# A change to a kernel

A Trainium2 kernel in raw Bass. Each change is traced through the code before it is run; then its result is given, and at the end why.

## The inputs

The reference program's inputs, by name, type and shape:

~~~text
x: float32 [32, 64, 512]
ctx_4096: float32 [32, 64, 512]
mask_1x1xSxS2_ff0: float32 [1, 1, 64, 64]
g_xattn: float32 [1]
g_ffn: float32 [1]
L0_xattn_Wq: float32 [4096, 512]
L0_xattn_Wk: float32 [1024, 512]
L0_xattn_Wv: float32 [1024, 512]
L0_xattn_Wo: float32 [512, 4096]
L0_xattn_q_norm_w: float32 [128]
L0_xattn_k_norm_w: float32 [128]
L0_ffn_gate_w: float32 [16, 512]
L0_ffn_w_gate_up: float32 [16, 256, 512]
L0_ffn_w_down: float32 [16, 512, 128]
L0_ffn_shared_w_gate_up: float32 [1024, 512]
L0_ffn_shared_w_down: float32 [512, 512]
~~~

## The kernel

This version passes the check below. Parts that the changes do not touch are left out, as marked.

~~~python
from contextlib import ExitStack
import numpy as np
import concourse.bass as bass
from concourse import mybir
F32 = mybir.dt.float32
F32R = mybir.dt.float32r
BF16 = mybir.dt.bfloat16
I32 = mybir.dt.int32
U32 = mybir.dt.uint32
ALU = mybir.AluOpType
ACT = mybir.ActivationFunctionType
AX = mybir.AxisListType.X
P = 128
B, S, D = 32, 64, 512
T = B * S
KD = D // P
H, KVH, HD = 32, 8, 128
HG = H // KVH
NT = T // P
CT = 2 * P
NC = T // CT
CB = CT // S
STEPS = KVH * NC
E, EI = 16, 128
SI = 512
NB = (2 * T + E * (P - 1)) // P + 1
NBX = NB + 2
EPS = 1e-5
KV_PIECES = ((0, 1024), (1024, 2048), (2048, 4096), (4096, 6144), (6144, 8192))
def build(nc, x, ctxT, wk, wv, w_att, w_shd, mask, g_x, g_f, q_w, k_w, gate, w_gu, w_dn, out):
    kbuf = nc.dram_tensor("kbuf", [STEPS, P, CT], F32, kind="Internal").ap()
    vbuf = nc.dram_tensor("vbuf", [STEPS, P, CT], F32, kind="Internal").ap()
    h2buf = nc.dram_tensor("h2buf", [T, D], F32, kind="Internal").ap()
    ybuf = nc.dram_tensor("ybuf", [NB * P, D], F32, kind="Internal").ap()
    slotbuf = nc.dram_tensor("slotbuf", [NB * P, 1], I32, kind="Internal").ap()
# ... lines 36 to 39 left out
    with ExitStack() as ctx:
        def sb(name, shape, dt=F32, stack=ctx):
            return stack.enter_context(nc.sbuf_tensor(name, shape, dt))
        def sem(name):
            return ctx.enter_context(nc.semaphore(name))
# ... lines 45 to 60 left out
        acc = sb("acc", [P, NT, D])
        accf = acc[:].rearrange("p n d -> p (n d)")
        with ExitStack() as a:
            hT = sb("hT", [P, NC, 2, KD, CT], F32R, a)
        wgu = sb("wgu", [P, E, KD * 2 * EI])
        with ExitStack() as a:
            W = [[sb(f"w{p}{'hl'[q]}", [P, 4096], F32R, a) for q in range(2)] for p in range(2)]
# ... lines 68 to 137 left out
        nb3 = sb("nb3", [P, NT])
        graw = sb("graw", [P, KD * E])
        with ExitStack() as a:
            g_hl = sb("g_hl", [P, KD, P], F32R, a)
        with ExitStack() as a:
            xg = [sb(f"xg{q}", [P, D], F32, a) for q in range(2)]
# ... lines 144 to 151 left out
        PS = [ctx.enter_context(nc.psum_tensor(f"ps{q}", [P, 512], F32)) for q in range(8)]
        setup_in, ident_ok, pool_const, const_act, const_dve = (
            sem("setup_in"), sem("ident_ok"), sem("pool_const"), sem("const_act"), sem("const_dve"))
        ctx_in, x_in, k_stored, v_stored = sem("ctx_in"), sem("x_in"), sem("k_stored"), sem("v_stored")
        kvw_in = [sem(f"kvw_in{q}") for q in range(len(KV_PIECES))]
# ... lines 157 to 159 left out
        v_done, v_evac, kT_done, kT_evac = sem("v_done"), sem("v_evac"), sem("kT_done"), sem("kT_evac")
        ln_st, ln_mv, ln_var, ln_rt, h_done, hT_done, hT_hi, hT_lo = (
            sem("ln_st"), sem("ln_mv"), sem("ln_var"), sem("ln_rt"), sem("h_done"), sem("hT_done"),
            sem("hT_hi"), sem("hT_lo"))
        w0_in, w_hi, w_lo, acc_zero = sem("w0_in"), sem("w_hi"), sem("w_lo"), sem("acc_zero")
        wr_in, kt_in, vt_in = sem("wr_in"), sem("kt_in"), sem("vt_in")
        q_done, q_copy, q_sq, ss_done, q_var, q_rt = (
# ... lines 167 to 178 left out
        shd_in, shd_hi, shd_lo = sem("shd_in"), sem("shd_hi"), sem("shd_lo")
        g_in, g_hi_ok, g_lo_ok, lg_done, lg_evac, lgt_done = (
            sem("g_in"), sem("g_hi_ok"), sem("g_lo_ok"), sem("lg_done"), sem("lg_evac"), sem("lgt_done"))
        tri_ok, rank_out = sem("tri_ok"), sem("rank_out")
        rt_sub, rt_exp, rt_dve, rank_in, rank_done, slot_ok = (
# ... lines 184 to 200 left out
        def _(sp):
            for s in (v_stored, k_stored, *y_st, *h2_stored):
                sp.sem_inc(s, 16)
            sp.dma_start(craw[:], ctxT[0]).then_inc(ctx_in, 16)
            for z, (c0, c1) in enumerate(KV_PIECES):
                if z == 3:
                    sp.dma_start(xt[0][:], x[0]).then_inc(x_in, 16)
                src = (wk, wv)[c0 // 4096][:, c0 % 4096:c0 % 4096 + c1 - c0]
                sp.dma_start(accf[:, c0:c1], src).then_inc(kvw_in[z], 16)
            sp.dma_start(qkw[:, 0:1], q_w).then_inc(setup_in, 16)
            sp.dma_start(qkw[:, 1:2], k_w).then_inc(setup_in, 16)
            for j, g in enumerate((g_x, g_f)):
                sp.dma_start(gcol[:, j:j + 1], g.to_broadcast([P, 1])).then_inc(setup_in, 16)
            for j in range(2):
                sp.dma_start(maskb[j * S:(j + 1) * S, :], mask).then_inc(setup_in, 16)
            for n in range(NT):
                if n + 1 < NT:
                    if n >= 1:
                        sp.wait_ge(h_done, n)
                    sp.wait_ge(x_in, 16 * (n + 1))
                    sp.dma_start(xt[(n + 1) % 2][:], x[n + 1]).then_inc(x_in, 16)
                if n % 2 == 0:
                    c = n // 2 + 1
                    sp.wait_ge(ctx_hi, c)
                    sp.wait_ge(ctx_lo, c)
                    sp.dma_start(craw[:], ctxT[c % NC]).then_inc(ctx_in, 16)
                if n == 1:
                    sp.wait_ge(kvw_lo, 3)
                    sp.dma_start(accf[:, 0:4096].rearrange("p (s n) -> p s n", s=NC),
                                 w_att[0:NC].rearrange("s p n -> p s n")).then_inc(w0_in, 16)
                sp.wait_ge(v_evac, 2 * n + 4)
                sp.dma_start(v_st[n // 2, n % 2], vo[:].rearrange("p (g t) -> p g t", g=KVH)).then_inc(v_stored, 16)
                sp.wait_ge(kT_evac, 2 * n + 4)
                sp.dma_start(k_st[n // 2, n % 2], ko[:]).then_inc(k_stored, 16)
            sp.wait_ge(v_stored, 16 * NT + 16)
            sp.wait_ge(k_stored, 16 * NT + 16)
            sp.wait_ge(w_hi, 8)
            sp.wait_ge(w_lo, 8)
            sp.dma_start(kt[:].rearrange("p b t -> p (b t)"), kbuf[0]).then_inc(kt_in, 16)
            sp.dma_start(vt[:].rearrange("p b t -> p (b t)"), vbuf[0]).then_inc(vt_in, 16)
            sp.dma_start(graw[:], gate).then_inc(g_in, 16)
            def next_loads(i, x_tiles=None):
                sp.wait_ge(s_done, i + 1)
                sp.dma_start(kt[:].rearrange("p b t -> p (b t)"), kbuf[i + 1]).then_inc(kt_in, 16)
                sp.wait_ge(v_split, 2 * i + 2)
                sp.dma_start(vt[:].rearrange("p b t -> p (b t)"), vbuf[i + 1]).then_inc(vt_in, 16)
                if x_tiles is not None:
                    x_tiles()
                sp.wait_ge(w_hi, i + 8)
                sp.wait_ge(w_lo, i + 8)
                sp.dma_start(wraw[:], w_att[i + NC]).then_inc(wr_in, 16)
            with sp.Fori(0, STEPS - NC) as i:
                next_loads(i)
            next_loads(STEPS - NC)
            sp.dma_start(xt3[0][:], x[0]).then_inc(x3_in[0], 16)
            sp.dma_start(xt3[1][:], x[1]).then_inc(x3_in[1], 16)
            next_loads(STEPS - NC + 1)
            with sp.Fori(0, NC - 3) as t:
                def x_tiles():
                    for q in range(2):
                        sp.wait_ge(x1_done, 2 * t + 1 + q)
                        sp.dma_start(xt3[q][:], x[2 * t + 2 + q]).then_inc(x3_in[q], 16)
                next_loads(t + STEPS - NC + 2, x_tiles)
            sp.wait_ge(w_hi, STEPS + 7)
            sp.wait_ge(w_lo, STEPS + 7)
            sp.dma_start(wraw[:], w_att[STEPS - 1 + NC]).then_inc(wr_in, 16)
            sp.wait_ge(pT_done, STEPS)
            sp.dma_start(draw[:], w_shd).then_inc(shd_in, 16)
            sp.dma_start(slotbuf.rearrange("(p b) o -> p (b o)", p=P), zi[:]).then_inc(zero_st, 16)
            for n in range(2 * (NC - 2), NT):
                sp.wait_ge(x1_done, n - 1)
                sp.dma_start(xt3[n % 2][:], x[n]).then_inc(x3_in[n % 2], 16)
            for q in range(4):
                sp.wait_ge(h2_done, q + 1)
                sp.dma_start(h2_t[q], h2[q][:]).then_inc(h2_stored[q], 16)
            with sp.Fori(0, NT // 4 - 1) as m:
                for q in range(4):
                    sp.wait_ge(h2_act, 4 * m + q + 1)
# ... lines 279 to 284 left out
            def load_gate_up(c):
                sp.wait_ge(gu_done, 8 * c + 8)
                sp.dma_start(wgu[:, bass.ds(4 * c, 4), :],
                             w_gu[bass.ds(4 * c, 4)].rearrange("e p n -> p e n")).then_inc(wgu_in, 16)
            with sp.Fori(0, 3) as c:
                load_gate_up(c)
            sp.wait_ge(scat, 16 * 2 * NT)
            sp.dma_start(srow[:], slotbuf.rearrange("(b p) o -> b (p o)", p=P)).then_inc(srow_in, 16)
            load_gate_up(3)
            with sp.Fori(0, NB // 2) as bb:
                for q in range(2):
                    b = 2 * bb + q
                    sp.wait_ge(ye_ok, b + 3)
                    sp.dma_start(y_t[b], ye[q][:]).then_inc(y_st[q], 16)
            with sp.Fori(0, NT) as n:
                sp.wait_ge(add2, n + 1)
                sp.dma_start(out[n], acc[:, n, :]).then_inc(out_st, 16)
            sp.wait_ge(out_st, 16 * NT)
            sp.wait_ge(wdn_in, 16)
            sp.wait_ge(wgu_in, 64)
        @block.gpsimd
        def _(pool):
            pool.memset(mhalf[:], -0.5).then_inc(pool_const, 1)
            pool.memset(ident[:], 0.0).then_inc(ident_ok, 1)
            pool.wait_ge(ident_ok, 1)
            pool.affine_select(out=ident[:], in_=ident[:], compare_op=ALU.not_equal, fill=1.0, base=0,
                               pattern=[[-1, P]], channel_multiplier=1).then_inc(ident_ok, 1)
            pool.memset(zi[:], 0).then_inc(pool_const, 1)
            pool.memset(sidx[:], 0).then_inc(pool_const, 1)
            pool.memset(ones[:], 1.0).then_inc(pool_const, 1)
            pool.memset(onesb[:], 1.0).then_inc(pool_const, 1)
            pool.memset(tri[:], 1.0).then_inc(pool_const, 1)
            pool.wait_ge(pool_const, 6)
            pool.affine_select(out=tri[:], in_=tri[:], compare_op=ALU.is_gt, fill=0.0, base=0,
                               pattern=[[1, P]], channel_multiplier=-1).then_inc(pool_const, 1)
            pool.iota(iota_e[:], pattern=[[1, E]], base=0, channel_multiplier=0,
                      allow_small_or_imprecise_dtypes=True).then_inc(pool_const, 1)
            pool.iota(iota_b[:], pattern=[[1, NBX]], base=0, channel_multiplier=0,
                      allow_small_or_imprecise_dtypes=True).then_inc(pool_const, 1)
            pool.iota(tok[:], pattern=[[P, NT]], base=0, channel_multiplier=1).then_inc(pool_const, 1)
            pool.wait_ge(pool_const, 10)
            with pool.Fori(0, NT) as n:
                pool.wait_ge(ln_var, n + 1)
                pool.tensor_tensor(rs1[:], ve1[:], mhalf[:, 0:1], ALU.pow).then_inc(ln_rt, 1)
                pool.wait_ge(k_var, n + 1)
                pool.tensor_tensor(kr[:], kv_[:], mhalf[:, 0:KVH], ALU.pow).then_inc(k_rt, 1)
            pool.wait_ge(kvw_lo, len(KV_PIECES))
            pool.memset(accf[:, 4096:8192], 0.0).then_inc(acc_zero, 1)
            pool.wait_ge(w_hi, 8)
            pool.wait_ge(w_lo, 8)
            pool.wait_ge(v_stored, 16 * NT + 16)
            pool.wait_ge(k_stored, 16 * NT + 16)
            pool.memset(onec[:], 1.0).then_inc(acc_zero, 1)
            for t in (ah, al):
                pool.memset(t[:, 1].rearrange("p h b s -> p (h b s)").bitcast(F32), 0.0).then_inc(acc_zero, 1)
            pool.memset(accf[:, 0:4096], 0.0).then_inc(acc_zero, 1)
            def split_squares(j):
                flat = lambda t: t.rearrange("p b h s -> p (b h s)")
                part = [flat(sqb[:, z, 0]) for z in range(3)]
                pool.wait_ge(q_sq, 2 * j + 1)
                pool.wait_ge(sq_b1, 2 * j + 1)
                pool.tensor_tensor(flat(sq[:, 0]), flat(sq[:, 0]), part[0], ALU.subtract).then_inc(sq_pool, 1)
                pool.wait_ge(sq_pool, 3 * j + 1)
                pool.sem_inc(pool_mark, 1)
                pool.tensor_copy(part[1], flat(sq[:, 0])).then_inc(sq_pool, 1)
                pool.wait_ge(sq_pool, 3 * j + 2)
                pool.tensor_tensor(part[2], flat(sq[:, 0]), part[1], ALU.subtract).then_inc(sq_pool, 1)
            def inverse_root(j):
                pool.wait_ge(q_var, j + 1)
                pool.tensor_tensor(qr[:], qv[:], mhalf[:, 0:8], ALU.pow).then_inc(q_rt, 1)
            with pool.Fori(0, STEPS) as j:
                split_squares(j)
                inverse_root(j)
                pool.wait_ge(vt_in, 16 * j + 16)
                pool.wait_ge(pv_done, 2 * j + 2)
                pool.sem_inc(pool_mark, 1)
                pool.tensor_copy(vhl[0][:], vt[:]).then_inc(v_split, 1)
                pool.wait_ge(v_split, 2 * j + 1)
                pool.tensor_tensor(vhl[1][:], vt[:], vhl[0][:], ALU.subtract).then_inc(v_split, 1)
            for z in range(2):
                ts = slice(z * 8, z * 8 + 8)
                pool.wait_ge(var3, z + 1)
                pool.tensor_tensor(rs3[:, ts], ve3[:, ts], mhalf[:, 0:8], ALU.pow).then_inc(rt3, 1)
            pool.wait_ge(shd_hi, 1)
            pool.wait_ge(o_done, 2 * STEPS + 1)
            pool.tensor_tensor(W[1][0][:, 2048:4096], draw[:], W[1][0][:, 0:2048], ALU.subtract).then_inc(shd_lo, 1)
            pool.wait_ge(slot_ok, 1)
            pool.wait_ge(zero_st, 16)
            for s in range(2):
                for n in range(NT):
                    pool.indirect_dma_start(slotbuf, bass.IndirectOffsetOnAxis(sli[:, s, n:n + 1], 0),
                                            tok[:, n:n + 1], None).then_inc(scat, 16)
            pool.wait_ge(sidx_ok, 1)
            for q in range(4):
                pool.wait_ge(h2_stored[q], 16 * (NT // 4) + 16)
            with pool.Fori(0, NBX // 2) as m:
                for q in range(2):
                    b = 2 * m + q
                    pool.wait_ge(xgT_done, b + 1)
                    pool.tensor_copy(icur[q][:], sidx[:, bass.ds(b, 1)]).then_inc(ic_ok, 1)
                    pool.wait_ge(ic_ok, b + 1)
                    pool.sem_inc(pool_mark, 1)
                    pool.indirect_dma_start(xg[q][:], None, h2buf,
                                            bass.IndirectOffsetOnAxis(icur[q][:, 0:1], 0)).then_inc(xg_in[q], 16)
            pool.wait_ge(y_st[0], 16 * (NB // 2) + 16)
            pool.wait_ge(y_st[1], 16 * (NB // 2) + 16)
            for n in range(NT):
                if n >= 4:
                    pool.wait_ge(add2, n - 3)
                for s, (y, y_in) in enumerate(((y1, y1_in), (y2, y2_in))):
                    pool.indirect_dma_start(y[n % 4][:], None, ybuf,
                                            bass.IndirectOffsetOnAxis(sli[:, s, n:n + 1], 0)).then_inc(y_in[n % 4], 16)
        def pv_view(bp, b2):
            return PS[4 + b2][:, bp * 256:(bp + 1) * 256].rearrange("p (h s) -> p h s", s=S)
        def split_product(pe, dst, l_hi, l_lo, r_hi, r_lo, first, last):
            pe.matmul(dst, l_hi, r_lo, start=first, stop=False)
            pe.matmul(dst, l_lo, r_hi, start=False, stop=False)
            return pe.matmul(dst, l_hi, r_hi, start=False, stop=last)
        @block.tensor
        def _(pe):
# ... lines 405 to 408 left out
            def kv_half(j, cp, tt):
                for k in range(KD):
                    if j == 0 and k % 2 == 0:
                        pe.wait_ge(kvw_lo, k // 2 + 1)
                    w = slice((j % 2) * 2048 + k * 512, (j % 2) * 2048 + (k + 1) * 512)
                    ts = slice(tt * P, (tt + 1) * P)
                    mm = split_product(pe, PS[j][:], c_hi[cp][:, k, ts], c_lo[cp][:, k, ts],
                                       W[j // 2][0][:, w], W[j // 2][1][:, w], k == 0, k == KD - 1)
                return mm
            with pe.Fori(0, NC // 2) as m:
                for cp in range(2):
                    for tt in range(2):
# ... lines 421 to 444 left out
            def q_head(hp, h, chunk, w):
                for k in range(KD):
                    c0 = k * 512 + (2 * hp + h) * P
                    hc = [hT[:, bass.ds(chunk, 1), x_, k, :].rearrange("p a t -> p (a t)") for x_ in range(2)]
                    mm = split_product(pe, PS[hp][:, h * CT:(h + 1) * CT], w[0][:, c0:c0 + P],
                                       w[1][:, c0:c0 + P], hc[0], hc[1], k == 0, k == KD - 1)
                return mm
            def scores(j):
                pe.wait_ge(q_copy, 2 * j + 2)
                pe.wait_ge(kt_in, 16 * j + 16)
                for hp in range(2):
                    for b in range(CB):
                        for h in range(2):
                            mm = pe.matmul(PS[3][h * S:(h + 1) * S, (CB * hp + b) * S:(CB * hp + b + 1) * S],
                                           qs[:, hp, b, h], kt[:, b, :], start=True, stop=True)
                mm.then_inc(s_done, 1)
            def q_sums(j):
                pe.wait_ge(sq_pool, 3 * j + 3)
                pe.wait_ge(sq_b1, 2 * j + 2)
                pe.wait_ge(sq_b2, j + 1)
                pe.wait_ge(sq_b3, j + 1)
                for hp in range(2):
                    for b in range(CB):
                        for z in range(3):
                            mm = pe.matmul(PS[2][:, CB * hp + b:CB * hp + b + 1],
                                           sqb[:, z, hp, b].rearrange("p h s -> p (h s)"), onec[:],
                                           start=(z == 0), stop=(z == 2))
                mm.then_inc(ss_done, 1)
            def project_out(bp, w_o, heads):
                for h in heads:
                    c0 = 2048 + h * 512
                    lh, ll = (t[:, bp, h].rearrange("p b s -> p (b s)") for t in (ah, al))
                    mm = split_product(pe, PS[6 + bp][:], lh, ll, w_o[0][:, c0:c0 + 512],
                                       w_o[1][:, c0:c0 + 512], h == 0, h == HG - 1)
                if heads[-1] == HG - 1:
                    mm.then_inc(o_done, 1)
            def transpose_probs(i):
                for m in range(4):
                    if m % 2 == 0:
                        pe.wait_ge(p_ready, 2 * i + 1 + m // 2)
                    src = pb[:, CB * (m // 2) + 2 * (m % 2):CB * (m // 2) + 2 * (m % 2) + 2, :]
                    mm = pe.transpose(PS[2 + m % 2][:, m // 2 * P:(m // 2 + 1) * P], src.rearrange("p b s -> p (b s)"), ident[:])
                mm.then_inc(pT_done, 1)
# ... lines 488 to 501 left out
            def step(i, chunk_q, w_q, w_o, w_before, q_ready, o_ready):
                if q_ready is not None:
                    pe.wait_ge(w_lo, q_ready)
                pe.wait_ge(sq_b1, 2 * i + 1)
                q_head(0, 0, chunk_q, w_q)
# ... lines 507 to 516 left out
                project_out(1, w_before, (3,))
                pe.wait_ge(w_lo, o_ready)
                pe.wait_ge(a_hi, 4 * i + 6)
                pe.wait_ge(a_lo, 4 * i + 6)
                pe.wait_ge(acc_done, 2 * i + 2)
                project_out(0, w_o, (0, 1, 2, 3))
            pe.wait_ge(w_lo, 4)
            for hp in range(2):
                q_head(hp, 0, 0, W[0])
                q_head(hp, 1, 0, W[0]).then_inc(q_done, 1)
            scores(0)
            pe.wait_ge(acc_zero, 4)
            q_sums(0)
            def group(i0, p, last=False):
                step(i0, 1, W[p], W[p], W[1 - p], None, i0 + 8)
                with pe.Fori(0, NC - 2) as t:
                    step(i0 + 1 + t, t + 2, W[p], W[p], W[p], None, i0 + 8)
                if not last:
                    step(i0 + NC - 1, 0, W[1 - p], W[p], W[p], i0 + 12, i0 + 8)
            with pe.Fori(0, KVH // 2 - 1) as gg:
                for p in range(2):
                    group(2 * NC * gg + NC * p, p)
# ... lines 539 to 555 left out
            def transpose_h2(n):
                if n < 4:
                    pe.wait_ge(h2_done, n + 1)
                else:
                    pe.wait_ge(h2_act, n - 3)
                    pe.wait_ge(h2T_lo, n - 3)
                for k in range(KD):
                    mm = pe.transpose(PS[n % 4][:, k * P:(k + 1) * P], h2[n % 4][:, k * P:(k + 1) * P], ident[:])
                mm.then_inc(h2T_done, 1)
            for n in range(4):
                transpose_h2(n)
            for c in range(4):
# ... lines 568 to 574 left out
                for k in range(KD):
                    for x_ in (1, 0):
                        mm = pe.matmul(PS[4 + c][:], g_hl[:, k, :], hT[:, 2 * c:2 * c + 2, x_, k, :],
                                       start=(k == 0 and x_ == 1), stop=(k == KD - 1 and x_ == 0))
                mm.then_inc(lg_done, 1)
            def gate_up(c, it, halves=(0, 1)):
                if halves[0] == 0:
                    pe.wait_ge(act_f, 4 * c + it + 1)
                for u in halves:
                    for k in range(KD):
                        c0 = k * 2 * SI + u * SI + it * P
                        mm = split_product(pe, PS[2 * (it % 2) + u][:], W[0][0][:, c0:c0 + P],
                                           W[0][1][:, c0:c0 + P], hT[:, bass.ds(2 * c, 2), 0, k, :],
                                           hT[:, bass.ds(2 * c, 2), 1, k, :], k == 0, k == KD - 1)
                    mm.then_inc(gu_done, 1)
            def down(c, it):
                pe.wait_ge(act_lo, 4 * c + it + 1)
                for tl in range(4):
                    if it == 0:
                        pe.wait_ge(sh_done, 4 * c + tl + 1)
                    c0 = it * 512
                    mm = split_product(pe, PS[4 + tl][:], W[1][1][:, c0 + tl * P:c0 + (tl + 1) * P],
                                       W[1][1][:, 2048 + c0 + tl * P:2048 + c0 + (tl + 1) * P],
                                       W[1][0][:, c0:c0 + 512], W[1][0][:, 2048 + c0:2048 + c0 + 512],
                                       it == 0, it == 3)
                    if it == 3:
                        mm.then_inc(dn_done, 1)
            def shared(c):
                for it in range(3):
                    gate_up(c, it)
                down(c, 0)
                gate_up(c, 3)
                for it in range(1, 4):
                    down(c, it)
# ... lines 609 to 630 left out
            for it in range(4):
                down(0, it)
            with pe.Fori(1, 3) as c:
                shared(c)
            gate_up(3, 0)
# ... lines 636 to 640 left out
            def expert_T(b, q):
                pe.wait_ge(xg_in[q], 8 * (b - q) + 16)
                for k in range(KD):
                    mm = pe.transpose(PS[q][:, k * P:(k + 1) * P], xg[q][:, k * P:(k + 1) * P], ident[:])
                mm.then_inc(xgT_done, 1)
            def expert_gate_up(b, q, e, ks):
                for k in ks:
                    mm = pe.matmul(PS[2 + q][:, 0:2 * EI], xgT[q][:, k, :],
                                   wgu[:, bass.ds(e, 1), k * 2 * EI:(k + 1) * 2 * EI].rearrange("p a n -> p (a n)"),
                                   start=(k == 0), stop=(k == KD - 1))
                if ks[-1] == KD - 1:
                    mm.then_inc(eg_done, 1)
            def expert_of(b, early=False):
                e = pe.value_load(ebi[0:1, bass.ds(b, 1)], min_val=0, max_val=E - 1)
                if early:
                    loads = pe.value_load(ebw[0:1, bass.ds(b, 1)], min_val=48, max_val=64)
                    pe.wait_ge(wgu_in, loads)
                return e
            def expert_down(b, q):
                e = expert_of(b)
                pe.wait_ge(eT_evac, b + 1)
                pe.wait_ge(ye_ok, b + 1)
                pe.matmul(PS[5 + q][:], acteT[:], wdn[:, bass.ds(e, 1), :].rearrange("p a n -> p (a n)"),
                          start=True, stop=True).then_inc(ed_done, 1)
# ... lines 665 to 675 left out
            def expert_step(b, q, early=False):
                expert_T(b + 2, q)
                e = expert_of(b + 1, early)
                pe.wait_ge(xgT_evac, b + 2)
                expert_gate_up(b + 1, 1 - q, e, (0, 1))
                pe.wait_ge(e_act, b + 1)
                pe.transpose(PS[4][:, 0:P], acte[:], ident[:]).then_inc(eT_done, 1)
                expert_gate_up(b + 1, 1 - q, e, (2, 3))
                expert_down(b, q)
            for b in range(2):
                expert_step(b, b, early=True)
            pe.wait_ge(wgu_in, 64)
            with pe.Fori(1, NB // 2) as m:
                for q in range(2):
                    expert_step(2 * m + q, q)
# ... lines 691 to 696 left out
        def _(act):
# ... lines 698 to 700 left out
            act.wait_ge(ctx_in, 16)
            act.copy(c_hi[0][:], craw[:]).then_inc(ctx_hi, 1)
            for z, (c0, c1) in enumerate(KV_PIECES):
                act.wait_ge(kvw_in[z], 16)
                act.copy(W[c0 // 4096][0][:, c0 % 4096:c0 % 4096 + c1 - c0], accf[:, c0:c1]).then_inc(kvw_hi, 1)
            act.wait_ge(setup_in, 96)
            act.activation(tg[:], gcol[:], ACT.Tanh).then_inc(const_act, 1)
            act.wait_ge(const_dve, 1)
            def split_first(slices):
                for z in slices:
                    act.copy(W[0][0][:, z * 512:(z + 1) * 512], accf[:, z * 512:(z + 1) * 512]).then_inc(w_hi, 1)
            def kv_tile(c, n, cp, tt, n_last=False):
                if tt == 1:
                    act.wait_ge(ctx_in, 16 * c + 32)
                    act.copy(c_hi[1 - cp][:], craw[:]).then_inc(ctx_hi, 1)
                for j in range(2):
                    act.wait_ge(k_done, 2 * n + 1 + j)
                    act.activation(ksq[:, j].rearrange("p g d -> p (g d)"), PS[j][:],
                                   ACT.Square).then_inc(k_sq, 1)
                if n_last:
                    act.wait_ge(w0_in, 16)
                    act.wait_ge(k_done, 2 * NT)
                    split_first(range(0, 4))
                act.wait_ge(v_stored, 16 * n + 16)
                for j in range(2):
                    act.wait_ge(v_done, 2 * n + 1 + j)
                    act.copy(vo[:, j * 512:(j + 1) * 512], PS[2 + j][:]).then_inc(v_evac, 1)
                act.wait_ge(hT_done, n + 1)
                act.copy(hT[:, bass.ds(c, 1), 0, :, tt * P:(tt + 1) * P].rearrange("p a k t -> p (a k) t"),
                         PS[6][:].rearrange("p (k t) -> p k t", k=KD)).then_inc(hT_hi, 1)
                act.wait_ge(k_stored, 16 * n + 16)
                for j in range(2):
                    act.wait_ge(kT_done, 2 * n + 1 + j)
                    act.activation(ko[:, 4 * j:4 * j + 4, :].rearrange("p g t -> p (g t)"), PS[4 + j][:],
                                   ACT.Copy, scale=wqk[:, 0:1]).then_inc(kT_evac, 1)
            with act.Fori(0, NC // 2 - 1) as m:
                for cp in range(2):
                    for tt in range(2):
                        kv_tile(2 * m + cp, 4 * m + 2 * cp + tt, cp, tt)
            for n in range(NT - 4, NT):
                kv_tile(n // 2, n, n // 2 % 2, n % 2, n_last=(n == NT - 1))
            split_first(range(4, 8))
            act.wait_ge(v_stored, 16 * NT + 16)
            act.wait_ge(k_stored, 16 * NT + 16)
            act.wait_ge(w_lo, 8)
            act.wait_ge(g_in, 16)
            act.wait_ge(const_dve, 2)
            act.copy(g_hl[:, :, 0:E], graw[:].rearrange("p (k e) -> p k e", k=KD)).then_inc(g_hi_ok, 1)
            q_view = lambda hp: PS[hp][:].rearrange("p (h b s) -> p b h s", h=2, b=CB)
            def q_out(hp, j):
                act.wait_ge(q_done, 2 * j + 1 + hp)
                act.copy(qs[:, hp], q_view(hp)).then_inc(q_copy, 1)
            def squares(hp, j):
                act.wait_ge(ss_done, j + 1)
                act.activation(sq[:, hp], q_view(hp), ACT.Square).then_inc(q_sq, 1)
                act.activation(sqb[:, 0, hp], q_view(hp), ACT.Square).then_inc(sq_b1, 1)
            def squares_2(j):
                act.wait_ge(sq_r, j + 1)
                act.copy(sqb[:, 1, 1], sq[:, 1]).then_inc(sq_b2, 1)
            def exps(j):
                for hp in range(2):
                    act.wait_ge(s_sub, 2 * j + 1 + hp)
                    act.activation(pb[:, CB * hp:CB * hp + CB, :], pb[:, CB * hp:CB * hp + CB, :], ACT.Exp).then_inc(
                        s_exp, 1)
            for hp in range(2):
                q_out(hp, 0)
                squares(hp, 0)
            squares_2(0)
            exps(0)
            def probs_hi(i):
                act.wait_ge(pT_done, i + 1)
                for bp in range(2):
                    act.copy(pt[0][:, bp, :], PS[2 + bp][:, 0:HG * S]).then_inc(pT_hi, 1)
            def a_hi_tile(i, bp):
                if bp == 1:
                    act.wait_ge(o_done, 2 * i + 1)
                    act.wait_ge(a_lo, 4 * i + 6)
                for b2 in range(2):
                    act.wait_ge(pv_done, 2 * i + 3 + b2)
                    act.copy(ah[:, bp, :, b2, :], pv_view(bp, b2)).then_inc(a_hi, 1)
            def split_slice(i, w, sl):
                act.wait_ge(wr_in, 16 * i + 16)
                act.copy(w[0][:, bass.ds(sl * 512, 512)] if not isinstance(sl, int) else
                         w[0][:, sl * 512:(sl + 1) * 512], wraw[:]).then_inc(w_hi, 1)
            def act_step(i, w, sl):
                act.wait_ge(s_done, i + 1)
                q_out(0, i + 1)
                squares(0, i + 1)
                probs_hi(i)
                q_out(1, i + 1)
                squares(1, i + 1)
                a_hi_tile(i, 0)
                squares_2(i + 1)
                a_hi_tile(i, 1)
                split_slice(i, w, sl)
                exps(i + 1)
            with act.Fori(0, KVH // 2 - 1) as gg:
                for p in range(2):
                    i0 = 2 * NC * gg + NC * p
                    with act.Fori(0, NC) as t:
                        act_step(i0 + t, W[1 - p], t)
            for p in range(2):
                i0 = STEPS - 2 * NC + NC * p
                with act.Fori(0, NC - p) as t:
                    act_step(i0 + t, W[1 - p], t)
            probs_hi(STEPS - 1)
# ... lines 807 to 809 left out
            act.wait_ge(shd_in, 16)
            act.copy(W[1][0][:, 0:2048], draw[:]).then_inc(shd_hi, 1)
            for n in range(NT):
                act.wait_ge(h2T_done, n + 1)
                act.copy(hT[:, n // 2, 0, :, (n % 2) * P:(n % 2 + 1) * P],
                         PS[n % 4][:].rearrange("p (k t) -> p k t", k=KD)).then_inc(h2T_hi, 1)
                if n + 4 < NT:
# ... lines 817 to 821 left out
            for c in range(4):
                act.wait_ge(lg_done, c + 1)
                act.copy(lgT[:, c * 512:(c + 1) * 512], PS[4 + c][0:E, :]).then_inc(lg_evac, 1)
                act.copy(lgT2[:, c * 512:(c + 1) * 512], PS[4 + c][2 * E:3 * E, :]).then_inc(lg_evac, 1)
            def silu_split(c, first=False):
                for it in range(4):
                    act.wait_ge(gu_done, 8 * c + 2 * it + 1)
                    act.wait_ge(act_f, 4 * c + it + 2)
                    act.activation(sgt[0][:], PS[2 * (it % 2)][:], ACT.Silu).then_inc(sil, 1)
                    if first and it == 0:
                        act.wait_ge(rt_sub, 1)
                        act.activation(rb[:], ra[:], ACT.Exp).then_inc(rt_exp, 1)
                    act.wait_ge(act_f, 4 * c + it + 3)
                    act.copy(W[1][1][:, it * 512:(it + 1) * 512], aft[0][:]).then_inc(act_hi, 1)
            silu_split(0, first=True)
            with act.Fori(1, 4) as c:
                silu_split(c)
            def xT_out(b, q):
                act.wait_ge(xgT_done, b + 3)
                act.copy(xgT[q][:].rearrange("p k t -> p (k t)"), PS[q][:]).then_inc(xgT_evac, 1)
            def silu(b, q):
                act.wait_ge(eg_done, b + 1)
                act.activation(sge[:], PS[2 + q][:, 0:EI], ACT.Silu).then_inc(e_sil, 1)
# ... lines 845 to 847 left out
            silu(0, 0)
            with act.Fori(0, NB // 2) as m:
                for q in range(2):
                    b = 2 * m + q
# ... lines 852 to 856 left out
        def _(dve):
# ... lines 858 to 865 left out
            for z, (c0, c1) in enumerate(KV_PIECES):
                dve.wait_ge(kvw_hi, z + 1)
                cs = slice(c0 % 4096, c0 % 4096 + c1 - c0)
                dve.tensor_tensor(W[c0 // 4096][1][:, cs], accf[:, c0:c1], W[c0 // 4096][0][:, cs],
                                  ALU.subtract).then_inc(kvw_lo, 1)
            dve.wait_ge(setup_in, 96)
            dve.tensor_tensor(wqk[:], qkw[:, 0:1], qkw[:, 1:2], ALU.mult).then_inc(const_dve, 1)
            def rest_first(slices):
                for z in slices:
                    dve.wait_ge(w_hi, z + 1)
                    cs = slice(z * 512, (z + 1) * 512)
                    dve.tensor_tensor(W[0][1][:, cs], accf[:, cs], W[0][0][:, cs], ALU.subtract).then_inc(w_lo, 1)
            def kv_tile(c, n, cp, tt, n_last=False):
                dve.wait_ge(x_in, 16 * n + 16)
                dve.bn_stats(st1[:], xt[tt][:]).then_inc(ln_st, 1)
                dve.wait_ge(ln_st, n + 1)
                dve.sem_inc(dve_mark, 1)
                dve.bn_aggr(mv1[:], st1[:]).then_inc(ln_mv, 1)
                dve.wait_ge(ln_mv, n + 1)
                dve.tensor_scalar(ve1[:], mv1[:, 1:2], EPS, None, ALU.add).then_inc(ln_var, 1)
                if tt == 1:
                    dve.wait_ge(ctx_hi, c + 2)
                    dve.tensor_tensor(c_lo[1 - cp][:], craw[:], c_hi[1 - cp][:],
                                      ALU.subtract).then_inc(ctx_lo, 1)
                dve.wait_ge(ln_rt, n + 1)
                dve.tensor_scalar(h1[:], xt[tt][:], mv1[:, 0:1], rs1[:, 0:1], ALU.subtract,
                                  ALU.mult).then_inc(h_done, 1)
                dve.wait_ge(k_sq, 2 * n + 2)
                dve.tensor_reduce(kss[:], ksq[:].rearrange("p j g d -> p (j g) d"), AX,
                                  ALU.add).then_inc(k_ss, 1)
                dve.wait_ge(k_ss, n + 1)
                dve.tensor_scalar(kv_[:], kss[:], 1.0 / HD, EPS, ALU.mult, ALU.add).then_inc(k_var, 1)
                dve.wait_ge(k_rt, n + 1)
                for j in range(2):
                    dve.tensor_tensor(kn[:, 4 * j:4 * j + 4, :],
                                      PS[j][:].rearrange("p (g d) -> p g d", d=HD),
                                      kr[:, 4 * j:4 * j + 4].unsqueeze(2).to_broadcast([P, 4, HD]),
                                      ALU.mult).then_inc(kn_done, 1)
                if n_last:
                    rest_first(range(0, 4))
                dve.wait_ge(hT_hi, n + 1)
                ts = slice(tt * P, (tt + 1) * P)
                dve.tensor_tensor(hT[:, bass.ds(c, 1), 1, :, ts].rearrange("p a k t -> p (a k) t"),
                                  PS[6][:].rearrange("p (k t) -> p k t", k=KD),
                                  hT[:, bass.ds(c, 1), 0, :, ts].rearrange("p a k t -> p (a k) t"),
                                  ALU.subtract).then_inc(hT_lo, 1)
            with dve.Fori(0, NC // 2 - 1) as m:
                for cp in range(2):
                    for tt in range(2):
                        kv_tile(2 * m + cp, 4 * m + 2 * cp + tt, cp, tt)
            for n in range(NT - 4, NT):
                kv_tile(n // 2, n, n // 2 % 2, n % 2, n_last=(n == NT - 1))
            rest_first(range(4, 8))
            def squares_rest(j):
                dve.wait_ge(sq_b1, 2 * j + 2)
                dve.wait_ge(q_sq, 2 * j + 2)
                dve.tensor_tensor(sq[:, 1], sq[:, 1], sqb[:, 0, 1], ALU.subtract).then_inc(sq_r, 1)
            def squares_last(j):
                dve.wait_ge(sq_r, j + 1)
                dve.wait_ge(sq_b2, j + 1)
                dve.tensor_tensor(sqb[:, 2, 1], sq[:, 1], sqb[:, 1, 1], ALU.subtract).then_inc(sq_b3, 1)
            def add_out(count, bp, tile):
                dve.wait_ge(o_done, count)
                dst = accf[:, bass.ds(tile * D, D)] if not isinstance(tile, int) else \
                    accf[:, tile * D:(tile + 1) * D]
                dve.tensor_tensor(dst, PS[6 + bp][:], dst, ALU.add).then_inc(acc_done, 1)
            def a_rest(i, bp):
                for b2 in range(2):
                    dve.wait_ge(a_hi, 4 * i + 5 + 2 * bp + b2)
                    dve.tensor_tensor(al[:, bp, :, b2, :], pv_view(bp, b2), ah[:, bp, :, b2, :],
                                      ALU.subtract).then_inc(a_lo, 1)
            def softmax(j, *meanwhile):
                per_row = lambda t: t[:].unsqueeze(2).to_broadcast([P, 8, S])
                dve.wait_ge(ss_done, j + 2)
                dve.tensor_scalar(qv[:], PS[2][:, 0:8], HD * EPS, None, ALU.add).then_inc(q_var, 1)
                half = lambda t, hp: t[:, CB * hp:CB * hp + CB, :]
                half_row = lambda t, hp: t[:, CB * hp:CB * hp + CB].unsqueeze(2).to_broadcast([P, CB, S])
                if meanwhile:
                    meanwhile[0]()
                dve.wait_ge(q_rt, j + 1)
                dve.wait_ge(s_done, j + 1)
                dve.tensor_tensor(pb[:], PS[3][:].rearrange("p (b s) -> p b s", s=S), per_row(qr),
                                  ALU.mult).then_inc(s_scaled, 1)
                dve.wait_ge(s_scaled, j + 1)
                dve.tensor_tensor(pb[:], pb[:], maskb[:].unsqueeze(1).to_broadcast([P, 8, S]),
                                  ALU.add).then_inc(s_masked, 1)
                dve.wait_ge(s_masked, j + 1)
                dve.tensor_reduce(mx[:], pb[:], AX, ALU.max).then_inc(s_max, 1)
                dve.wait_ge(s_max, j + 1)
                for hp in range(2):
                    dve.tensor_tensor(half(pb, hp), half(pb, hp), half_row(mx, hp), ALU.subtract).then_inc(s_sub, 1)
                if meanwhile:
                    meanwhile[1]()
                dve.wait_ge(s_exp, 2 * j + 2)
                dve.tensor_reduce(sm[:], pb[:], AX, ALU.add).then_inc(s_sum, 1)
                dve.wait_ge(s_sum, j + 1)
                dve.reciprocal(rc[:], sm[:]).then_inc(s_rcp, 1)
                dve.wait_ge(s_rcp, j + 1)
                for hp in range(2):
                    dve.tensor_tensor(half(pb, hp), half(pb, hp), half_row(rc, hp), ALU.mult).then_inc(p_ready, 1)
            def probs_lo(i):
                for bp in range(2):
                    dve.wait_ge(pT_hi, 2 * i + 1 + bp)
                    dve.tensor_tensor(pt[1][:, bp, :], PS[2 + bp][:, 0:HG * S], pt[0][:, bp, :],
                                      ALU.subtract).then_inc(pT_evac, 1)
            def slice_lo(i, w, sl):
                dve.wait_ge(w_hi, i + 9)
                ws = bass.ds(sl * 512, 512) if not isinstance(sl, int) else slice(sl * 512, (sl + 1) * 512)
                dve.tensor_tensor(w[1][:, ws], wraw[:], w[0][:, ws], ALU.subtract).then_inc(w_lo, 1)
            def residual(n, b):
                row = acc[:, n, :] if isinstance(n, int) else acc[:, bass.ds(n, 1), :].rearrange("p a d -> p (a d)")
                st = st3[:, n, :] if isinstance(n, int) else st3[:, bass.ds(n, 1), :].rearrange("p a d -> p (a d)")
                dve.wait_ge(x3_in[b], 8 * (n - b) + 16)
                dve.scalar_tensor_tensor(out=row, in0=row, scalar=tg[:, 0:1], in1=xt3[b][:],
                                         op0=ALU.mult, op1=ALU.add).then_inc(x1_done, 1)
                dve.wait_ge(x1_done, n + 1)
                dve.bn_stats(st, row).then_inc(st_done, 1)
            def dve_step(i, w, sl, tile, tile_before, complete=(None, None)):
                probs_lo(i)
                if complete[0] is not None:
                    residual(complete[0], 1)
                squares_rest(i + 1)
                a_rest(i, 0)
                squares_last(i + 1)
                if complete[1] is not None:
                    residual(complete[1], 0)
                def while_root():
                    add_out(2 * i + 1, 1, tile_before)
                    a_rest(i, 1)
                softmax(i + 1, while_root, lambda: add_out(2 * i + 2, 0, tile))
                slice_lo(i, w, sl)
            dve.wait_ge(v_stored, 16 * NT + 16)
            dve.wait_ge(k_stored, 16 * NT + 16)
            dve.wait_ge(pool_const, 10)
            dve.tensor_copy(trib[:], tri[:]).then_inc(tri_ok, 1)
            dve.memset(g_hl[:].rearrange("p k e -> p (k e)").bitcast(F32), 0.0).then_inc(const_dve, 1)
            dve.wait_ge(g_hi_ok, 1)
            dve.wait_ge(const_dve, 2)
            dve.tensor_tensor(g_hl[:, :, 2 * E:3 * E], graw[:].rearrange("p (k e) -> p k e", k=KD), g_hl[:, :, 0:E],
                              ALU.subtract).then_inc(g_lo_ok, 1)
            dve.wait_ge(acc_zero, 5)
            squares_rest(0)
            squares_last(0)
            softmax(0)
            def group(i0, p):
                dve_step(i0, W[1 - p], 0, 0, NT - 1)
                with dve.Fori(0, NC - 2) as t:
                    dve_step(i0 + 1 + t, W[1 - p], t + 1, 2 * t + 2, 2 * t + 1)
                dve_step(i0 + NC - 1, W[1 - p], NC - 1, NT - 2, NT - 3)
            with dve.Fori(0, KVH // 2 - 1) as gg:
                for p in range(2):
                    group(2 * NC * gg + NC * p, p)
            group(STEPS - 2 * NC, 0)
            i0 = STEPS - NC
            dve_step(i0, W[0], 0, 0, NT - 1)
            dve.wait_ge(const_act, 1)
            dve_step(i0 + 1, W[0], 1, 2, 1, (None, 0))
            with dve.Fori(0, NC - 3) as t:
                dve_step(i0 + 2 + t, W[0], t + 2, 2 * t + 4, 2 * t + 3, (2 * t + 1, 2 * t + 2))
            def statistics(z):
                for n in range(8 * z, 8 * z + 8):
                    dve.wait_ge(st_done, n + 1)
                    dve.bn_aggr(mv3[:, n, :], st3[:, n, :]).then_inc(mv_done, 1)
                dve.wait_ge(mv_done, 8 * z + 8)
                dve.tensor_scalar(ve3[:, 8 * z:8 * z + 8], mv3[:, 8 * z:8 * z + 8, 1], EPS, None,
                                  ALU.add).then_inc(var3, 1)
            def normalise(n):
                dve.wait_ge(rt3, n // 8 + 1)
                dve.tensor_scalar(h2[n % 4][:], acc[:, n, :], mv3[:, n, 0:1], rs3[:, n:n + 1], ALU.subtract,
                                  ALU.mult).then_inc(h2_done, 1)
            def shift(z):
                ts = slice(8 * z, 8 * z + 8)
                dve.wait_ge(rt3, z + 1)
                dve.scalar_tensor_tensor(out=nb3[:, ts], in0=mv3[:, ts, 0], scalar=-1.0, in1=rs3[:, ts],
                                         op0=ALU.mult, op1=ALU.mult).then_inc(nb_ok, 1)
            def h2T_rest(n):
                dve.wait_ge(h2T_hi, n + 1)
                part = [hT[:, n // 2, x_, :, (n % 2) * P:(n % 2 + 1) * P] for x_ in range(2)]
                dve.tensor_tensor(part[1], PS[n % 4][:].rearrange("p (k t) -> p k t", k=KD), part[0],
                                  ALU.subtract).then_inc(h2T_lo, 1)
# ... lines 1046 to 1072 left out
            def shared_in(c, it):
                dve.wait_ge(sil, 4 * c + it + 1)
                dve.wait_ge(gu_done, 8 * c + 2 * it + 2)
                if not (isinstance(c, int) and c == 0 and it == 0):
                    dve.wait_ge(act_lo, 4 * c + it)
                dve.tensor_tensor(aft[0][:], PS[2 * (it % 2) + 1][:], sgt[0][:], ALU.mult).then_inc(act_f, 1)
                dve.wait_ge(act_f, 4 * c + it + 3)
                dve.wait_ge(act_hi, 4 * c + it + 1)
                dve.tensor_tensor(W[1][1][:, 2048 + it * 512:2048 + (it + 1) * 512], aft[0][:],
                                  W[1][1][:, it * 512:(it + 1) * 512], ALU.subtract).then_inc(act_lo, 1)
            def shared_out(c):
                for tl in range(4):
                    dve.wait_ge(dn_done, 4 * c + tl + 1)
                    n = 4 * c + tl
                    dst = accf[:, n * D:(n + 1) * D] if isinstance(n, int) else accf[:, bass.ds(n * D, D)]
                    dve.scalar_tensor_tensor(out=dst, in0=PS[4 + tl][:], scalar=tg[:, 1:2], in1=dst,
                                             op0=ALU.mult, op1=ALU.add).then_inc(sh_done, 1)
            def shared(c):
                for it in range(4):
                    shared_in(c, it)
                shared_out(c)
            links = [0]
            def link(ins):
                links[0] += 1
                ins.then_inc(rt_dve, 1)
                dve.wait_ge(rt_dve, links[0])
            over_e = lambda t: t.unsqueeze(2).to_broadcast([P, NT, E])
            over_n = lambda t: t.unsqueeze(1).to_broadcast([P, NT, E])
            dve.wait_ge(lgt_done, 1)
            logits, logits2 = (PS[4][:, z * NT * E:(z + 1) * NT * E].rearrange("p (n e) -> p n e", e=E)
# ... lines 1103 to 1120 left out
            link(dve.tensor_tensor(cw[:, 1, :], m8[:, :, 1], rsr[:], ALU.mult))
            link(dve.tensor_scalar(cw[:], cw[:], tg[:, 1:2], None, ALU.mult))
            dve.wait_ge(st_done, 2 * NT)
            for s, oh in enumerate((oh1, oh2)):
# ... lines 1125 to 1129 left out
            dve.tensor_copy(ra[:].rearrange("p n e -> p (n e)"), PS[5][:, 0:NT * E]).then_inc(rank_out, 1)
            dve.tensor_scalar(stb[:], PS[6][:, 0:E], 1.0 / P, None, ALU.mult).then_inc(rank_out, 1)
            shared_in(0, 2)
            dve.wait_ge(rank_out, 2)
# ... lines 1134 to 1136 left out
            link(dve.tensor_tensor(stb[:], endb[:], nbk[:], ALU.subtract))
            link(dve.tensor_scalar(stb[:], stb[:], float(P), None, ALU.mult))
            link(dve.tensor_tensor(ra[:], ra[:], over_n(stb[:]), ALU.add))
            shared_in(0, 3)
# ... lines 1141 to 1146 left out
            link(dve.tensor_reduce(ebf[:], ebt, AX, ALU.add))
            link(dve.tensor_scalar(ebf[:], ebf[:], float(E - 1), None, ALU.min))
            link(dve.tensor_copy(ebi[:], ebf[:]))
            link(dve.tensor_scalar(ebf[:], ebf[:], float(3 * E // 4), 16.0, ALU.is_ge, ALU.mult))
            link(dve.tensor_scalar(ebf[:], ebf[:], 48.0, None, ALU.add))
            link(dve.tensor_copy(ebw[:], ebf[:]))
            dve.tensor_copy(sli[:], slf[:]).then_inc(slot_ok, 1)
            shared_out(0)
            with dve.Fori(1, 3) as c:
                shared(c)
            dve.wait_ge(srow_in, 16)
# ... lines 1158 to 1163 left out
            def gated(b, q):
                dve.wait_ge(e_sil, b + 1)
                dve.tensor_tensor(acte[:], PS[2 + q][:, EI:2 * EI], sge[:], ALU.mult).then_inc(e_act, 1)
            gated(0, 0)
            with dve.Fori(0, NB // 2) as m:
                for q in range(2):
                    b = 2 * m + q
# ... lines 1171 to 1191 left out
            dve.wait_ge(sh_done, 20)
            with dve.Fori(1, NT // 4) as m:
                combine(m)
def kernel(**inputs):
# ... lines 1196 to 1200 left out
    def by_k(w):
        return w.reshape(w.shape[0], KD, P).transpose(2, 1, 0)
    def halves(w):
        return pt(by_k(w).reshape(P, KD, 2, 512).transpose(0, 2, 1, 3).reshape(P, 4096))
# ... lines 1205 to 1226 left out
    aps = {k: nc.dram_tensor(f"in_{k}", v.shape, mybir.dt.from_np(v.dtype), kind="ExternalInput").ap()
           for k, v in arrays.items()}
    out = nc.dram_tensor("out_0", (NT, P, D), F32, kind="ExternalOutput").ap()
# ... lines 1230 to 1233 left out
~~~

## The check

Each version is built for the chip and then run in the instruction-level simulator with its race detector on. The run must end, and the outputs must be finite and agree with the reference within bounds. A version can fail by a data race, a semaphore race, a deadlock, NaN or inf, wrong values, a read of memory that it has not written, or a refusal by the build. The simulator fills memory that was never written with NaN and refuses most reads of bytes that still belong to an earlier tile. The race detector takes semaphore waits and drains, with what follows from them, as order. Queue order serves between TensorE's matmuls and transposes, except in the row-tile case below; on another engine it does not order a compute instruction's write after an earlier compute instruction's read, whatever the distance. It also counts as data races, when nothing orders them, two engines on one PSUM bank and 32-partition quadrant, reads included; two matmuls from different row tiles of one tiling mode into one bank and quadrant; and two Pool instructions in which different Q7 cores both read or both write the same 16 partitions, the cores being counted from each operand's start partition. A wait on an engine's compute instruction covers its earlier compute instructions. Most reads of SBUF or PSUM bytes last written under another tensor's name are refused, padding included.

## Change 1, to the kernel above

~~~diff
--- before.py
+++ after.py
@@ -234,8 +234,7 @@
                 sp.dma_start(k_st[n // 2, n % 2], ko[:]).then_inc(k_stored, 16)
             sp.wait_ge(v_stored, 16 * NT + 16)
             sp.wait_ge(k_stored, 16 * NT + 16)
-            sp.wait_ge(w_hi, 8)
-            sp.wait_ge(w_lo, 8)
+            sp.wait_ge(hT_lo, NT)
             sp.dma_start(kt[:].rearrange("p b t -> p (b t)"), kbuf[0]).then_inc(kt_in, 16)
             sp.dma_start(vt[:].rearrange("p b t -> p (b t)"), vbuf[0]).then_inc(vt_in, 16)
             sp.dma_start(graw[:], gate).then_inc(g_in, 16)
@@ -330,14 +329,12 @@
                 pool.tensor_tensor(kr[:], kv_[:], mhalf[:, 0:KVH], ALU.pow).then_inc(k_rt, 1)
             pool.wait_ge(kvw_lo, len(KV_PIECES))
             pool.memset(accf[:, 4096:8192], 0.0).then_inc(acc_zero, 1)
-            pool.wait_ge(w_hi, 8)
-            pool.wait_ge(w_lo, 8)
+            pool.wait_ge(hT_lo, NT)
             pool.wait_ge(v_stored, 16 * NT + 16)
             pool.wait_ge(k_stored, 16 * NT + 16)
             pool.memset(onec[:], 1.0).then_inc(acc_zero, 1)
             for t in (ah, al):
                 pool.memset(t[:, 1].rearrange("p h b s -> p (h b s)").bitcast(F32), 0.0).then_inc(acc_zero, 1)
-            pool.memset(accf[:, 0:4096], 0.0).then_inc(acc_zero, 1)
             def split_squares(j):
                 flat = lambda t: t.rearrange("p b h s -> p (b h s)")
                 part = [flat(sqb[:, z, 0]) for z in range(3)]
@@ -352,15 +349,23 @@
             def inverse_root(j):
                 pool.wait_ge(q_var, j + 1)
                 pool.tensor_tensor(qr[:], qv[:], mhalf[:, 0:8], ALU.pow).then_inc(q_rt, 1)
-            with pool.Fori(0, STEPS) as j:
-                split_squares(j)
-                inverse_root(j)
+            def split_v(j):
                 pool.wait_ge(vt_in, 16 * j + 16)
                 pool.wait_ge(pv_done, 2 * j + 2)
                 pool.sem_inc(pool_mark, 1)
                 pool.tensor_copy(vhl[0][:], vt[:]).then_inc(v_split, 1)
                 pool.wait_ge(v_split, 2 * j + 1)
                 pool.tensor_tensor(vhl[1][:], vt[:], vhl[0][:], ALU.subtract).then_inc(v_split, 1)
+            split_squares(0)
+            inverse_root(0)
+            split_v(0)
+            pool.wait_ge(w_hi, 8)
+            pool.wait_ge(w_lo, 8)
+            pool.memset(accf[:, 0:4096], 0.0).then_inc(acc_zero, 1)
+            with pool.Fori(1, STEPS) as j:
+                split_squares(j)
+                inverse_root(j)
+                split_v(j)
             for z in range(2):
                 ts = slice(z * 8, z * 8 + 8)
                 pool.wait_ge(var3, z + 1)
@@ -739,13 +744,9 @@
                         kv_tile(2 * m + cp, 4 * m + 2 * cp + tt, cp, tt)
             for n in range(NT - 4, NT):
                 kv_tile(n // 2, n, n // 2 % 2, n % 2, n_last=(n == NT - 1))
-            split_first(range(4, 8))
             act.wait_ge(v_stored, 16 * NT + 16)
             act.wait_ge(k_stored, 16 * NT + 16)
-            act.wait_ge(w_lo, 8)
-            act.wait_ge(g_in, 16)
-            act.wait_ge(const_dve, 2)
-            act.copy(g_hl[:, :, 0:E], graw[:].rearrange("p (k e) -> p k e", k=KD)).then_inc(g_hi_ok, 1)
+            act.wait_ge(hT_lo, NT)
             q_view = lambda hp: PS[hp][:].rearrange("p (h b s) -> p b h s", h=2, b=CB)
             def q_out(hp, j):
                 act.wait_ge(q_done, 2 * j + 1 + hp)
@@ -766,7 +767,11 @@
                 q_out(hp, 0)
                 squares(hp, 0)
             squares_2(0)
+            split_first(range(4, 8))
             exps(0)
+            act.wait_ge(g_in, 16)
+            act.wait_ge(const_dve, 2)
+            act.copy(g_hl[:, :, 0:E], graw[:].rearrange("p (k e) -> p k e", k=KD)).then_inc(g_hi_ok, 1)
             def probs_hi(i):
                 act.wait_ge(pT_done, i + 1)
                 for bp in range(2):
@@ -915,7 +920,6 @@
                         kv_tile(2 * m + cp, 4 * m + 2 * cp + tt, cp, tt)
             for n in range(NT - 4, NT):
                 kv_tile(n // 2, n, n // 2 % 2, n % 2, n_last=(n == NT - 1))
-            rest_first(range(4, 8))
             def squares_rest(j):
                 dve.wait_ge(sq_b1, 2 * j + 2)
                 dve.wait_ge(q_sq, 2 * j + 2)
@@ -996,6 +1000,9 @@
                 slice_lo(i, w, sl)
             dve.wait_ge(v_stored, 16 * NT + 16)
             dve.wait_ge(k_stored, 16 * NT + 16)
+            squares_rest(0)
+            squares_last(0)
+            softmax(0, lambda: rest_first(range(4, 8)), lambda: None)
             dve.wait_ge(pool_const, 10)
             dve.tensor_copy(trib[:], tri[:]).then_inc(tri_ok, 1)
             dve.memset(g_hl[:].rearrange("p k e -> p (k e)").bitcast(F32), 0.0).then_inc(const_dve, 1)
@@ -1004,9 +1011,6 @@
             dve.tensor_tensor(g_hl[:, :, 2 * E:3 * E], graw[:].rearrange("p (k e) -> p k e", k=KD), g_hl[:, :, 0:E],
                               ALU.subtract).then_inc(g_lo_ok, 1)
             dve.wait_ge(acc_zero, 5)
-            squares_rest(0)
-            squares_last(0)
-            softmax(0)
             def group(i0, p):
                 dve_step(i0, W[1 - p], 0, 0, NT - 1)
                 with dve.Fori(0, NC - 2) as t:
~~~

### Trace

1. Hunks.
- H1, SP: `w_hi`/`w_lo` ≥ 8 replaced by `hT_lo` ≥ 16 before the loads of `kt`, `vt`, `graw`.
- H2, Pool: same swap before the memsets of `onec`, `ah`, `al`; the memset of `accf[:, 0:4096]` leaves this block (`acc_zero`).
- H3, Pool: trip 0 peeled; waits `w_hi`, `w_lo` ≥ 8 and the `accf[:, 0:4096]` memset follow `split_v(0)`; the loop runs from 1.
- H4, ACT: `split_first(range(4, 8))`, the `w_lo` ≥ 8 wait and the `g_hl` copy leave; `hT_lo` ≥ 16 is added.
- H5, ACT: `split_first(4..7)` between `squares_2(0)` and `exps(0)`; the `g_hl` copy after `exps(0)`.
- H6, DVE: `rest_first(range(4, 8))` leaves.
- H7, H8, DVE: `squares_rest(0)`, `squares_last(0)`, `softmax(0, ...)` move ahead of the `trib`/`g_hl` block and of `acc_zero` ≥ 5; `rest_first(4..7)` runs inside the softmax.

2. What `hT_lo` ≥ 16 covers. It is the last DVE instruction of `kv_tile` at n = 15, after `dve.wait_ge(hT_hi, 16)`. It covers all DVE work of the K/V phase, `rest_first(0..3)` included. ACT's later `ko` copies are covered by `k_stored` ≥ 272, since the store waits `kT_evac` ≥ 2n+4. The old `w_lo` ≥ 8 also covered slices 4..7, which touch only `accf[:, 2048:4096]` and `W[0]`. Whether `kt`, `vt`, `graw`, `ah`, `al` share bytes with earlier tensors is in left-out lines; `acc` and `W` are live through the attention phase, so slices 4..7 are not readers of them.

3. `acc_zero` count. Pool increments: `accf[:, 4096:8192]` (1), `onec` (2), `ah` (3), `al` (4), then `accf[:, 0:4096]` (5). Order is as before. `pe.wait_ge(acc_zero, 4)` before `q_sums(0)` needs the first four, which depend on `kvw_lo`, `hT_lo`, `v_stored`, `k_stored` only. The fifth is now issued much later, and the five still come from Pool's compute instructions in the same order, so the wait for 4 has one meaning.

4. Deadlock in the prologue? Run it by hand.
- PE: `w_lo` ≥ 4 is met in the last `kv_tile`; `q_head` gives `q_done` 1, 2. `scores(0)` needs `q_copy` ≥ 2, `kt_in` ≥ 16.
- ACT: `q_out`, `squares` (`ss_done` ≥ 1; softmax waits j+2, so a preset of 1 follows from the passing counts) give `q_sq` 2, `sq_b1` 2. `squares_2(0)` needs `sq_r` ≥ 1.
- DVE: `squares_rest(0)` gives `sq_r` 1; `squares_last(0)` needs `sq_b2` 1, gives `sq_b3` 1.
- Pool: `split_squares(0)` gives `sq_pool` 3. PE `q_sums(0)` gives `ss_done` 2.
- DVE: `q_var` 1, then `rest_first(4..7)` needs `w_hi` 5..8. ACT issues those right after `squares_2(0)` with no wait in between. `w_lo` reaches 8.
- Pool: `inverse_root(0)` gives `q_rt` 1; `split_v(0)` needs `vt_in` 16 and `pv_done` ≥ 2. `a_hi_tile(0, 0)` waits `pv_done` ≥ 3 for the first real product, so 2 is a preset. Then the memset gives `acc_zero` 5.
- DVE: `s_sub` 2, ACT `exps(0)`, `p_ready` 2. DVE's `g_hl` memset gives `const_dve` 2; ACT, past `exps(0)`, copies and gives `g_hi_ok`; DVE subtracts and meets `acc_zero` ≥ 5.
Every wait is met; no cycle.

5. `split_first(4..7)` operands. It reads `accf[:, 2048:4096]`, written by the `w0_in` DMA; ACT waited `w0_in` ≥ 16 and `k_done` ≥ 32 in the last `kv_tile`. It writes `W[0][0][:, 2048:4096]`. Does PE read those columns meanwhile? `q_head` uses `c0 = k*512 + (2*hp+h)*128`, at most 1536+384+128 = 2048: disjoint. `project_out(0, w_o, ...)` at step 0 waits `w_lo` ≥ i0+8 = 8.

6. `project_out(1, w_before, ...)` at step 0 reads `W[1]` columns from 2048, with `ah[:, 1]`, `al[:, 1]` zero. `W[1]` holds the V weights from the K/V split; unchanged. `split_slice(0, W[1], 0)` writes columns 0:512 and raises `w_hi` to 9, after the eight; `slice_lo(0)` waits 9. SP's `next_loads(0)` still waits `w_hi`, `w_lo` ≥ 8 before loading `wraw`. The counts hold.

7. `accf[:, 0:4096]` memset. Readers: ACT slices (covered by `w_hi` ≥ 8), DVE slices (`w_lo` ≥ 8); both waits stand directly before it. Later users: `add_out(1, 1, 15)` at columns 7680:8192 and `add_out(2, 0, 0)` at 0:512, both in `dve_step(0)`, after `dve.wait_ge(acc_zero, 5)`. The prologue softmax has no `add_out`; its second callback is empty. Ordered on both sides.

8. Pool neighbours. Two Pool instructions on different start partitions could conflict, if nothing orders them and different Q7 cores both read or both write the same 16 partitions. The memset runs on 128 partitions from 0. Its neighbours: the `vhl[1]` subtract and `split_squares(1)` on `sq`, `sqb`. `vt` is loaded from `vbuf[0]` of shape [128, 256], so full height; `sq` comes from full-height PSUM. Same cores, and distinct tensors. Loop trips j = 1, 30, 63 wait `vt_in` 32, 496, 1024 and `v_split` 3, 61, 127, as before.

9. DVE lost `acc_zero` ≥ 5 ahead of `squares_rest(0)`. It stood ahead of DVE's writes to `sq[:, 1]`, `sqb[:, 2, 1]`, `qv`, `pb`. DVE still waits `v_stored`, `k_stored` ≥ 272. Its own K/V-phase reads: `squares_rest` waits `sq_b1` ≥ 2, from ACT, which waited `hT_lo` ≥ 16, so they are covered by what follows from that wait. Pool's K/V-phase reads of `ve1`, `kv_` precede `k_rt` ≥ 16, which DVE waited. `qv` follows `ss_done` 2, which follows `acc_zero` ≥ 4. `maskb` is covered by `setup_in` ≥ 96.

10. ACT lost `const_dve` ≥ 2 and `g_in` ahead of `q_out`. `qs`, `sq`, `sqb` writes now rest on `hT_lo`, `v_stored`, `k_stored`, `q_done`. PSUM banks 0, 1: PE's overwrite at `q_head` follows `w_lo` ≥ 4, issued after `kn_done` reads; unchanged. Bank 2: `q_sums(0)` follows `sq_b1` from ACT, after its `vo` copies through `v_stored`. Bank 3: `scores(0)` follows `q_copy`, likewise.

11. `g_hl` and `trib`, now written during the attention phase. Do they share bytes with live tensors? `g_hl` is allocated in a short `ExitStack` and first read in the router, after all attention steps, while its old write came before them; a shared attention tensor would have destroyed it. So its bytes, and those of `trib`, are free of attention tensors. Inside: memset → `const_dve` 2 → ACT copy to columns 0:16 → `g_hi_ok` → DVE subtract into 32:48, reading `graw`, covered through ACT's `g_in` wait. K/V-phase users of those bytes are covered on DVE by `s_exp`, from ACT. `acc_zero` ≥ 5 came after this block in both versions.

12. PE `step(0)`. Its first wait `sq_b1` ≥ 1 and the rest lie partly in left-out lines; the moved `W[0]` upper columns are closed in step 5, and `pb`, written by the moved `softmax(0)`, is read behind `p_ready`. No new shapes, operands or space.

13. Weighing. No cycle, no changed count, no value changed. The riskiest new access is Pool's late memset of `accf[:, 0:4096]` against the moved slices and the first `add_out`, closed by `pool.wait_ge(w_hi, 8)`, `pool.wait_ge(w_lo, 8)` and `dve.wait_ge(acc_zero, 5)`. The remaining doubt is byte sharing in the left-out allocations, which `hT_lo` ≥ 16 appears meant to cover. The version is expected to pass.

Verdict before the run: it passes the check (chance of passing: 77 in 100).

### Result

The version passed the check.

## Why change 1 passed

A near version deadlocked:

~~~text
DeadlockException: Deadlock detected!
simulate(): machine quiescent with 17 timeline(s) still parked — deadlock:
  core 0 I-1262: parked on SemWait { wait: SyncWait { sync_type: semaphore, id: 161, ant_name: Some("sq_b2"), wait_mode: sem_ge_imm, wait_value: Some(1), wait_reg: None }, receive_overhead_ns: 12 }
  core 0 I-231: parked on SemWait { wait: SyncWait { sync_type: semaphore, id: 163, ant_name: Some("v_split"), wait_mode: sem_ge_reg, wait_value: None, wait_reg: Some("SP_tmp_228") }, receive_overhead_ns: 0 }
[cut]
~~~

From that version to this one:

~~~diff
--- before.py
+++ after.py
@@ -921,5 +921,4 @@
             for n in range(NT - 4, NT):
                 kv_tile(n // 2, n, n // 2 % 2, n % 2, n_last=(n == NT - 1))
-            rest_first(range(4, 8))
             def squares_rest(j):
                 dve.wait_ge(sq_b1, 2 * j + 2)
~~~

The weakest place is the wait chain of the attention prologue, once `split_first(range(4, 8))` moved behind `squares_2(0)` on ScalarE. `squares_2(0)` waits `sq_r` ≥ 1, which only VectorE's `squares_rest(0)` gives, and `w_hi` 5 to 8 come only after it. VectorE must therefore reach `squares_rest(0)` with no wait on `w_hi` above 4. The change ensures that: it removes `rest_first(range(4, 8))` after the K/V loop and runs it in `softmax(0, lambda: rest_first(range(4, 8)), lambda: None)`.

The near version kept the early call. By the code, VectorE stops at `dve.wait_ge(w_hi, z + 1)` with z = 4, waiting for 5 with the count at 4, while ScalarE stops at `act.wait_ge(sq_r, j + 1)`. The `sq_b2` increment behind that wait never comes. The message shows I-1262 parked on `sq_b2` ≥ 1, likely TensorE in `q_sums(0)`, since VectorE never reaches `squares_last(0)`. I-231 on `v_split` is likely SP in `next_loads`, a downstream victim. The two lines of the cycle are not in the printed part of the message.

The rule comes from the code: a wait blocks its engine's stream, so two engines that each wait on the other's later increment stop. The Trainium skill ("Debugging Trainium Hangs") names unsatisfiable semaphore waits as a cause of hangs. A chip run: not run.

The trace in hindsight. Step 4 decided it: it put `squares_rest(0)` ahead of `rest_first(4..7)` and found `w_hi` 5..8 free of waits after `squares_2(0)`. Two steps slip without touching the verdict. Step 7 lists `add_out(1, 1, 15)` as a later user of the `accf[:, 0:4096]` memset, but its columns 7680:8192 lie outside that range; of the two calls named, only `add_out(2, 0, 0)` touches it. Step 11 says `g_hl` is first read in the router, but VectorE's subtract reads `g_hl[:, :, 0:E]` right after `g_hi_ok`; the router holds the first printed TensorE read. The counts recheck: 272, column 2048, 7680:8192, `vt_in` 32/496/1024, `v_split` 3/61/127.

Several steps rested on left-out lines. Steps 4 and 12 inferred the presets of `ss_done` (1) and `pv_done` (2) and the body of `step`; step 8 took the height of `vt` and `sq` from their sources; steps 2, 9, 10 and 11 argued byte sharing without the allocations. The pass settles these for the simulator: no cycle, and no unordered reuse of bytes behind `hT_lo` ≥ 16.

To carry over. When a producer block moves later in one engine's stream, find every wait in the other engines that needs the block's own increments, and check that none stands ahead of an increment that the producer's engine needs before it reaches the moved block.
